# Handling groups in pairs in the second layer's attention pass, and dividing the final layer norm among three engines

A Trainium2 kernel in raw Bass, reviewed for correctness before it was run.

## The reference

~~~python
import numpy as np
import jax
import jax.numpy as jnp
def _softmax(x, axis=-1):
    return jax.nn.softmax(x, axis=axis)
def _gelu(x):
    return jax.nn.gelu(x, approximate=True)
def _silu(x):
    return jax.nn.silu(x)
def _sigmoid(x):
    return jax.nn.sigmoid(x)
def _layernorm(x, axis=-1, eps=1e-05):
    m = jnp.mean(x, axis=axis, keepdims=True)
    v = jnp.var(x, axis=axis, keepdims=True)
    return (x - m) / jnp.sqrt(v + eps)
def _scatter_add(tgt, idx, src, axis=0):
    return tgt.at[idx].add(src)
def _segment_sum(src, seg, n):
    return jax.ops.segment_sum(src, seg, n)
kernel_name = 'mk_gnn_resnorm_d2_gnn_r8_3cdf98'
def setup_inputs(seed: int=0):
    np.random.seed(seed)
    _w = jnp.asarray
    def _rec_inputs():
        import jax
        import jax.numpy as jnp
        _gk = jax.random.key(seed)
        x = -0.0003713 + 1 * jax.random.normal(jax.random.fold_in(_gk, 1), (12500, 256), jnp.float32)
        src = jax.random.randint(jax.random.fold_in(_gk, 2), (200000,), 0, 12500, jnp.int32)
        dst = jax.random.randint(jax.random.fold_in(_gk, 3), (200000,), 0, 12500, jnp.int32)
        _o = jnp.argsort(dst, stable=True)
        src = src[_o]
        dst = dst[_o]
        edge_type_64 = jax.random.randint(jax.random.fold_in(_gk, 12), (200000,), 0, 64, jnp.int32)
        return (x, src, dst, edge_type_64)
    x, src, dst, edge_type_64 = _rec_inputs()
    def _L0_gnn_setup():
        import jax, jax.numpy as jnp
        import numpy as np
        N_NODES = 6250
        N_EDGES = 62500
        IN_DIM = 256
        HID = 64
        HEADS = 4
        N_REL = 64
        key = jax.random.key(seed)
        ks = jax.random.split(key, 16)
        s = 0.02
        return {'node_features': jax.random.normal(ks[0], (N_NODES, IN_DIM), jnp.float32), 'edge_index': jax.random.randint(ks[1], (2, N_EDGES), 0, N_NODES, jnp.int32), 'edge_relations': jax.random.randint(ks[2], (N_EDGES,), 0, N_REL, jnp.int32), 'query_emb': jax.random.normal(ks[3], (IN_DIM,), jnp.float32), 'Wq': jax.random.normal(ks[4], (IN_DIM, HID * HEADS), jnp.float32) * s, 'bq': jnp.zeros((HID * HEADS,), jnp.float32), 'Wk': jax.random.normal(ks[5], (IN_DIM, HID * HEADS), jnp.float32) * s, 'bk': jnp.zeros((HID * HEADS,), jnp.float32), 'Wv': jax.random.normal(ks[6], (IN_DIM, HID * HEADS), jnp.float32) * s, 'bv': jnp.zeros((HID * HEADS,), jnp.float32), 'rel_w': jax.random.normal(ks[7], (N_REL, HID), jnp.float32) * s, 'Wo': jax.random.normal(ks[8], (HID * HEADS, IN_DIM), jnp.float32) * s, 'bo': jnp.zeros((IN_DIM,), jnp.float32), 'gamma': jnp.ones((IN_DIM,), jnp.float32), 'beta': jnp.zeros((IN_DIM,), jnp.float32)}
    _L0_gnn_all = _L0_gnn_setup()
    _L0_gnn_in = {k: v for k, v in _L0_gnn_all.items() if k in ('query_emb', 'Wq', 'bq', 'Wk', 'bk', 'Wv', 'bv', 'rel_w', 'Wo', 'bo', 'gamma', 'beta')}
    del _L0_gnn_all
    def _L1_gnn_setup():
        import jax, jax.numpy as jnp
        import numpy as np
        N = 1250
        E = 40000
        D = 256
        key = jax.random.key(seed)
        ks = jax.random.split(key, 10)
        s = 1.0 / np.sqrt(D)
        return {'x0': jax.random.normal(ks[0], (N, D), jnp.float32), 'edge_index': jax.random.randint(ks[1], (2, E), 0, N, jnp.int32), 'W1': jax.random.normal(ks[2], (D, D), jnp.float32) * s, 'b1': jax.random.normal(ks[3], (D,), jnp.float32) * s, 'W2': jax.random.normal(ks[4], (D, D), jnp.float32) * s, 'b2': jax.random.normal(ks[5], (D,), jnp.float32) * s, 'wa1': jax.random.normal(ks[6], (D,), jnp.float32) * s, 'ba1': jax.random.normal(ks[7], (1,), jnp.float32) * s, 'wa2': jax.random.normal(ks[8], (D,), jnp.float32) * s, 'ba2': jax.random.normal(ks[9], (1,), jnp.float32) * s}
    _L1_gnn_all = _L1_gnn_setup()
    _L1_gnn_in = {k: v for k, v in _L1_gnn_all.items() if k in ('W1', 'b1', 'W2', 'b2', 'wa1', 'ba1', 'wa2', 'ba2')}
    del _L1_gnn_all
    return {'x': x, 'src': src, 'dst': dst, 'edge_type_64': edge_type_64, 'L0_gnn_query_emb': _L0_gnn_in['query_emb'], 'L0_gnn_Wq': _L0_gnn_in['Wq'], 'L0_gnn_bq': _L0_gnn_in['bq'], 'L0_gnn_Wk': _L0_gnn_in['Wk'], 'L0_gnn_bk': _L0_gnn_in['bk'], 'L0_gnn_Wv': _L0_gnn_in['Wv'], 'L0_gnn_bv': _L0_gnn_in['bv'], 'L0_gnn_rel_w': _L0_gnn_in['rel_w'], 'L0_gnn_Wo': _L0_gnn_in['Wo'], 'L0_gnn_bo': _L0_gnn_in['bo'], 'L0_gnn_gamma': _L0_gnn_in['gamma'], 'L0_gnn_beta': _L0_gnn_in['beta'], 'L1_gnn_W1': _L1_gnn_in['W1'], 'L1_gnn_b1': _L1_gnn_in['b1'], 'L1_gnn_W2': _L1_gnn_in['W2'], 'L1_gnn_b2': _L1_gnn_in['b2'], 'L1_gnn_wa1': _L1_gnn_in['wa1'], 'L1_gnn_ba1': _L1_gnn_in['ba1'], 'L1_gnn_wa2': _L1_gnn_in['wa2'], 'L1_gnn_ba2': _L1_gnn_in['ba2']}
def reference(x, src, dst, edge_type_64, L0_gnn_query_emb, L0_gnn_Wq, L0_gnn_bq, L0_gnn_Wk, L0_gnn_bk, L0_gnn_Wv, L0_gnn_bv, L0_gnn_rel_w, L0_gnn_Wo, L0_gnn_bo, L0_gnn_gamma, L0_gnn_beta, L1_gnn_W1, L1_gnn_b1, L1_gnn_W2, L1_gnn_b2, L1_gnn_wa1, L1_gnn_ba1, L1_gnn_wa2, L1_gnn_ba2):
    import jax
    import jax.numpy as jnp
    def _L0_gnn_ref(node_features, edge_index, edge_relations, query_emb, Wq, bq, Wk, bk, Wv, bv, rel_w, Wo, bo, gamma, beta):
        import jax, jax.numpy as jnp
        import numpy as np
        N_NODES = 6250
        N_EDGES = 62500
        IN_DIM = 256
        HID = 64
        HEADS = 4
        N_REL = 64
        N = node_features.shape[0]
        D = rel_w.shape[1]
        H = Wq.shape[1] // D
        enh = node_features + 0.1 * query_emb[None, :]
        Q = (enh @ Wq + bq).reshape(N, H, D)
        K = (enh @ Wk + bk).reshape(N, H, D)
        V = (enh @ Wv + bv).reshape(N, H, D)
        src, dst = (edge_index[0], edge_index[1])
        rel = rel_w[edge_relations]
        mod_k = K[src] + 0.2 * rel[:, None, :]
        scores = jnp.einsum('ehd,ehd->eh', Q[dst], mod_k) / D ** 0.5
        seg_max = jax.ops.segment_max(scores, dst, num_segments=N)
        ex = jnp.exp(scores - seg_max[dst])
        denom = jax.ops.segment_sum(ex, dst, num_segments=N)
        w = ex / denom[dst]
        agg = jax.ops.segment_sum(w[:, :, None] * V[src], dst, num_segments=N)
        deg = jax.ops.segment_sum(jnp.ones((src.shape[0],), jnp.float32), dst, num_segments=N)
        msgs = jnp.where(deg[:, None, None] > 0, agg, V)
        out = msgs.reshape(N, H * D) @ Wo + bo
        x = out + node_features
        mu = jnp.mean(x, axis=-1, keepdims=True)
        var = jnp.var(x, axis=-1, keepdims=True)
        return (x - mu) / jnp.sqrt(var + 1e-05) * gamma + beta
    def _L1_gnn_ref(x0, edge_index, W1, b1, W2, b2, wa1, ba1, wa2, ba2):
        import jax, jax.numpy as jnp
        import numpy as np
        N = 1250
        E = 40000
        D = 256
        n = x0.shape[0]
        leaky = lambda v: jax.nn.leaky_relu(v, 0.2)
        x0_i = leaky(x0 @ W1 + b1)
        x0_j = leaky(x0 @ W2 + b2)
        a1 = x0_i @ wa1 + ba1[0]
        a2 = x0_j @ wa2 + ba2[0]
        row, col = (edge_index[0], edge_index[1])
        att = jax.nn.sigmoid(a1[row] + a2[col])
        msg = att[:, None] * x0_j[col]
        out = jax.ops.segment_sum(msg, row, num_segments=n)
        return out + x0
    edge_index = jnp.stack([src, dst])
    x = _layernorm(x + _L0_gnn_ref(x, edge_index, edge_type_64, L0_gnn_query_emb, L0_gnn_Wq, L0_gnn_bq, L0_gnn_Wk, L0_gnn_bk, L0_gnn_Wv, L0_gnn_bv, L0_gnn_rel_w, L0_gnn_Wo, L0_gnn_bo, L0_gnn_gamma, L0_gnn_beta), axis=-1)
    x = _layernorm(x + _L1_gnn_ref(x, edge_index, L1_gnn_W1, L1_gnn_b1, L1_gnn_W2, L1_gnn_b2, L1_gnn_wa1, L1_gnn_ba1, L1_gnn_wa2, L1_gnn_ba2), axis=-1)
    return x
_drawn_inputs = setup_inputs
def setup_inputs(seed=0):
    import zlib
    import numpy as np
    out = dict(_drawn_inputs(seed))
    spreads = {'L0_gnn_bq': (0.0, 0.8),
     'L0_gnn_bk': (0.0, 2.0),
     'L0_gnn_bv': (0.0, 0.1),
     'L0_gnn_bo': (0.0, 0.1),
     'L0_gnn_gamma': (1.0, 0.2),
     'L0_gnn_beta': (0.0, 0.1)}
    factors = {'L0_gnn_query_emb': 5.262,
     'L0_gnn_Wq': 8.0,
     'L0_gnn_Wk': 8.0,
     'L0_gnn_Wv': 2.92,
     'L0_gnn_rel_w': 64.0,
     'L1_gnn_b1': 8.0}
    for name, (base, spread) in spreads.items():
        noise = np.random.default_rng([zlib.crc32(name.encode()), seed]).standard_normal(out[name].shape)
        drawn = base * np.exp(spread * noise) if base else spread * noise
        out[name] = jnp.asarray(drawn.astype(out[name].dtype))
    for name, factor in factors.items():
        out[name] = (out[name] * factor).astype(out[name].dtype)
    return out
~~~

## The kernel before

This version passed the check below.

Parts that the change does not touch are left out, as marked.

~~~python
import concourse.bass as bass
from concourse import mybir
from contextlib import ExitStack
fp32 = mybir.dt.float32
bf16 = mybir.dt.bfloat16
i32 = mybir.dt.int32
u8 = mybir.dt.uint8
ALU = mybir.AluOpType
ACT = mybir.ActivationFunctionType
AX = mybir.AxisListType
P = 128
N = 12500
E = 200000
D = 256
H = 4
DH = D // H
R = 64
NB = -(-N // P)
LAST_ROWS = N - (NB - 1) * P
T = -(-E // P)
U = 4
V = 4
TURN = U * V
LAG = 2
RING = 32
LANDING = RING // U
TG = -(-T // U)
LEAD = 5
ATT_RING = 8
KV_RING = 5
SPREAD = 4
PAIRS = U // 2
IDS = U + PAIRS
X_RING = 6
DEEP = 10
G = -(-(T + NB - 1) // TURN) * V
QUARTER = G // 4
S = G * U
BANKS = -(-S // 512)
C = S // P
AW = D + H
XW = D + 4
LOGN = 18
FREE = 11
F = (1 << LOGN) // P
NODE_BITS = 14
NODE_MASK = (1 << NODE_BITS) - 1
KEY_BIAS = 1 << 30
PAD_NODE = NB * P - 1
EPS = 1e-5
LOWEST = -1.0e30
# ... lines 52 to 62 left out
MERGES, MERGED_AT, MERGED_IN = plan_merges()
class Serial:
    def __init__(self, eng, sem, per_loop=0):
        self.eng, self.sem, self.per_loop, self.n, self.turn = eng, sem, per_loop, 0, 0
    def __call__(self, ins):
        self.n += 1
        ins.then_inc(self.sem, 1)
        self.eng.wait_ge(self.sem, self.turn + self.n)
    def enter(self, i, per_turn):
        self.turn, self.start, self.per = i * per_turn, self.n, per_turn
    def leave(self, turns):
        assert self.n - self.start == self.per, (self.n, self.start, self.per)
        self.n, self.turn = self.start + self.per * turns, 0
def block_pairs(eng, body):
    body(0, 0)
    body(1, 1)
# ... lines 79 to 89 left out
def early(b, n=2):
    return isinstance(b, int) and b < n
def skewed(eng, stages, step=None):
    deepest = max(lag for lag, _ in stages)
    first = -(-(deepest + 4) // 4) * 4
# ... lines 95 to 108 left out
    for i in range(last, NB + deepest):
        turn(i, i % 4)
def rows_of(b):
    return LAST_ROWS if isinstance(b, int) and b == NB - 1 else P
def blocks_of(nc, eng, places, g):
    at = (g % QUARTER) * U
    return nc.values_load_multi_w_load_instructions(
        places[g // QUARTER * 32:g // QUARTER * 32 + 1, at:at + U], engines=[eng.engine], min_val=0, max_val=NB - 1,
        skip_runtime_bounds_check_because="the merged order of tiles and blocks ends at the last block")[1]
def slots_of(nc, eng, slots, g):
    at = (g % QUARTER) * U
    return nc.values_load_multi_w_load_instructions(
        slots[g // QUARTER * 32:g // QUARTER * 32 + 1, at:at + U], engines=[eng.engine], min_val=0, max_val=RING - 1,
        skip_runtime_bounds_check_because="the numbers were cut to the ring's size")[1]
def gnn_kernel(nc, x, src, dst, edge_type, query, wq, bq, wk, bk, wv, bv, rel_w, wo, bo, gamma, beta,
               w1, b1, w2, b2, wa1, ba1, wa2, ba2, out):
    with ExitStack() as ctx:
        def sb(name, shape, dt=fp32):
            return ctx.enter_context(nc.sbuf_tensor(name, shape, dt))
        def dram(name, shape, dt=fp32):
            return nc.dram_tensor(name, shape, dt, kind="Internal").ap()
        t = {"spent": []}
# ... lines 131 to 145 left out
        with ExitStack() as layer0:
            t["other0"] = layer0.enter_context(nc.sbuf_tensor("other0", [P, S], i32))
            t["places0"] = layer0.enter_context(nc.sbuf_tensor("places0", [P, S // 4], i32))
            t["score"] = layer0.enter_context(nc.sbuf_tensor("score", [P, S * H], fp32))
            t["keys"] = [layer0.enter_context(nc.sbuf_tensor(f"keys{u}", [P, F], i32)) for u in range(2)]
            t["two_signs"] = layer0.enter_context(nc.sbuf_tensor("two_signs", [P, 8], fp32))
# ... lines 152 to 163 left out
        with ExitStack() as middle:
            t["score"] = middle.enter_context(nc.sbuf_tensor("scratch", [P, 16 * D], fp32))
# ... lines 166 to 169 left out
def project(nc, t, query, wq, bq, wk, bk, wv, bv):
    x, tab, ident, ones = t["x"], t["node_tab"], t["ident"], t["ones"]
    with ExitStack() as ctx:
        def sb(name, shape, dt=fp32):
            return ctx.enter_context(nc.sbuf_tensor(name, shape, dt))
        def pb(name, shape):
            return [ctx.enter_context(nc.psum_tensor(f"{name}{u}", shape, fp32)) for u in range(2)]
        def sem(name):
            t["spent"].append(ctx.enter_context(nc.semaphore(name)))
# ... lines 179 to 198 left out
        def _(sp):
# ... lines 200 to 209 left out
            for n, a in enumerate((bq, bk, bv)):
                sp.dma_start(b_wide[:, n * D:(n + 1) * D], a.partition_broadcast(P)).then_inc(biases_in, 16)
            sp.wait_ge(pads_set, 1)
            for n, a in enumerate((t["src"], t["dst"])):
# ... lines 214 to 224 left out
            for u in range(4):
                sp.wait_ge(kv_stored[u], 16 * len(range(u, NB, 4)))
        @block.gpsimd
        def _(pool):
# ... lines 229 to 286 left out
        def _(dve):
            pair = [keys[0][:, :].bitcast(fp32), keys[1][:, :].bitcast(fp32)]
            def sort():
# ... lines 290 to 305 left out
                for k in range(1, FREE + 1):
# ... lines 307 to 311 left out
                    else:
                        v = z[:, F // 2:F]
                    dve.wait_ge(key_step, done)
                    dve.tensor_scalar(v, v, -1.0, None, ALU.mult).then_inc(key_step, 1)
                    done += 1
                    yield
                    if k == FREE:
                        dve.wait_ge(key_step, done)
                        dve.tensor_scalar(z, z, sign[:, 0:1], None, ALU.mult).then_inc(key_step, 1)
                        done += 1
                        yield
                    for j in range(k - 1, -1, -1):
                        a, b = (v.rearrange("p (n two d) -> p n two d", two=2, d=1 << j) for v in (pair[now], pair[1 - now]))
                        dve.wait_ge(key_step, done)
                        dve.tensor_tensor(b[:, :, 0, :], a[:, :, 0, :], a[:, :, 1, :], ALU.min)
                        yield
# ... lines 328 to 331 left out
                assert now == MERGES[0][1]
                dve.wait_ge(key_step, done)
            sorting = sort()
            dve.wait_ge(biases_in, 3 * 16)
            dve.wait_ge(bias_ready, 1)
            for b in range(NB):
# ... lines 338 to 344 left out
                dve.scalar_tensor_tensor(tab[:, b * AW:b * AW + D], ps_q[b % 2][:, :], float(DH) ** -0.5, b_wide[:, 0:D],
                                         ALU.mult, ALU.add).then_inc(q_kept, 1)
                if b >= 6 and b % 3:
                    next(sorting, None)
# ... lines 349 to 351 left out
def build_steps(nc, t, layer):
    with ExitStack() as ctx:
        def sb(name, shape, dt=fp32):
            return ctx.enter_context(nc.sbuf_tensor(f"{name}_{layer}", shape, dt))
        def sem(name):
            t["spent"].append(ctx.enter_context(nc.semaphore(f"{name}_{layer}")))
# ... lines 358 to 374 left out
        ps_tile = ctx.enter_context(nc.psum_tensor(f"ps_tile_{layer}", [P, BANKS * 4, P], fp32))
        ps_val = [ctx.enter_context(nc.psum_tensor(f"ps_val{k}_{layer}", [P, 4, P], fp32)) for k in range(BANKS)]
# ... lines 377 to 391 left out
        def _(sp):
# ... lines 393 to 405 left out
            sp.wait_ge(nodes_set, 1)
            sp.dma_start(t["local0_in"], local[:, :]).then_inc(stored, 16)
            by_chunk = t["what_rows"].rearrange("(c g) h k e -> g c h k e", g=P // U)
            sp.wait_ge(what_copied, 1)
            for half in range(2):
                for k in range(U):
                    sp.dma_start(by_chunk[:, :, half, k, :], turned_what[k::U, 0, :, :]).then_inc(stored, 16)
            sp.wait_ge(what_copied, 2)
            for half in range(2):
                for j in range(PAIRS):
                    sp.dma_start(by_chunk[:, :, half, U + j, :], turned_what[2 * j + half::U, 1, :, :]).then_inc(stored, 16)
            sp.wait_ge(stored, (1 + 2 * IDS) * 16)
        @block.gpsimd
        def _(pool):
# ... lines 420 to 437 left out
        def _(act):
# ... lines 439 to 442 left out
            for n, (v, chunks) in enumerate(fills):
                if v > 0:
                    into = what[:, 1, :] if v == 2 else other
                    act.wait_ge(val_ready, n + 1)
                    nc.scalar.copy(into[:, chunks[0] * P:(chunks[-1] + 1) * P].rearrange("p (c s) -> p c s", s=P),
                                   ps_val[n % BANKS][:, 0:len(chunks), :]).then_inc(val_left[n % BANKS], 1)
            for k in range(BANKS):
                act.wait_ge(val_left[k], len(range(k, len(fills), BANKS)))
# ... lines 451 to 532 left out
def edge_scores(nc, t, rel_w):
    with ExitStack() as ctx:
        def sb(name, shape, dt=fp32):
            return ctx.enter_context(nc.sbuf_tensor(name, shape, dt))
        def pb(name, shape, dt=fp32):
            return ctx.enter_context(nc.psum_tensor(name, shape, dt))
        def sem(name):
            t["spent"].append(ctx.enter_context(nc.semaphore(name)))
# ... lines 541 to 551 left out
        rows_in, rows_used = [nc.alloc_semaphore(name=f"s_rows_in{u}") for u in range(KV_RING)], sem("s_rows_used")
# ... lines 553 to 718 left out
def softmax_numerators(nc, t):
    with ExitStack() as ctx:
        def sb(name, shape, dt=fp32):
            return ctx.enter_context(nc.sbuf_tensor(name, shape, dt))
        def sem(name):
            t["spent"].append(ctx.enter_context(nc.semaphore(name)))
            return t["spent"][-1]
        W = S * H
# ... lines 727 to 743 left out
        ps_y = [ctx.enter_context(nc.psum_tensor(f"ps_y{u}", [P, H, P], fp32)) for u in range(2)]
        ps_rows = ctx.enter_context(nc.psum_tensor("ps_rows", [P, 4 * 512], fp32))
        ps_carry = ctx.enter_context(nc.psum_tensor("ps_carry", [P, 2, C, H], fp32))
# ... lines 747 to 896 left out
def aggregate(nc, t):
    with ExitStack() as ctx:
        def sb(name, shape, dt=fp32):
            return ctx.enter_context(nc.sbuf_tensor(name, shape, dt))
        def sem(name):
            return ctx.enter_context(nc.semaphore(name))
# ... lines 903 to 906 left out
        ps_sum = [ctx.enter_context(nc.psum_tensor(f"ps_sum{u}", [P, U, 512], fp32)) for u in range(2)]
# ... lines 908 to 922 left out
        def _(pool):
            for spent in t["spent"]:
                pool.sem_clear(spent)
            for g in range(G):
                pool.wait_ge(rows_in[g % DEEP], 16 * (g // DEEP + 1))
                weight = t["score"][:, g * U * H:(g + 1) * U * H].rearrange("p (k h) -> p k h", h=H)
                by_head = terms[g % DEEP][:, :, 0:D].rearrange("p k (h d) -> p k h d", h=H)
                nc.gpsimd.tensor_tensor(by_head, by_head, weight.unsqueeze(3).broadcast_to([P, U, H, DH]), ALU.mult).then_inc(weighed, 1)
        @block.scalar
        def _(act):
            def measure(g):
                if g >= 3:
                    act.wait_ge(hot_ready, g - 2)
# ... lines 936 to 939 left out
            def put_weights(g):
                if g >= DEEP:
                    act.wait_ge(summed, g - DEEP + 1)
                nc.scalar.copy(terms[g % DEEP][:, :, D:AW],
                               t["score"][:, g * U * H:(g + 1) * U * H].rearrange("p (k h) -> p k h", h=H)).then_inc(weights_put, 1)
            def encode(g):
                if g >= 4:
                    act.wait_ge(summed, g - 3)
                act.wait_ge(far_ready, g + 1)
                nc.scalar.activation(hot[g % 4][:, 0:by_act(g), :], far[g % 3][:, 0:by_act(g), :], ACT.Relu, scale=-1.0, bias=t["ones"][:, 0:1]).then_inc(hot_ready, 1)
            measure(0)
            for g in range(G):
# ... lines 952 to 956 left out
        def _(dve):
# ... lines 958 to 962 left out
            def encode_last(g):
                at = g * U + U - 1
                if g >= 4:
                    dve.wait_ge(summed, g - 3)
                dve.tensor_scalar(hot[g % 4][:, U - 1, :], ps_iota, t["local0"][:, at:at + 1], None, ALU.is_equal).then_inc(last_hot, 1)
            dve.tensor_copy(ps_iota, t["iota"][:, :]).then_inc(iota_put, 1)
            dve.wait_ge(iota_put, 1)
# ... lines 970 to 972 left out
            for g in range(G):
                for k, acc in enumerate(sums):
                    if g * U + k:
                        dve.wait_ge(added, g * U + k)
                    if k == 0:
                        dve.wait_ge(summed, g + 1)
                    dve.tensor_tensor(acc, acc, ps_sum[g % 2][:, k, 0:AW], ALU.add).then_inc(added, 1)
                    if k == 0 and g % 2 and g + 4 < G:
                        encode_last(g + 4)
# ... lines 982 to 986 left out
        def _(pe):
            for g in range(G):
# ... lines 989 to 995 left out
                for k in range(U):
                    last = nc.tensor.matmul(ps_sum[g % 2][:, k, 0:AW], hot[g % 4][:, k, :], terms[g % DEEP][:, k, :],
                                            start=True, stop=True)
                last.then_inc(summed, 1)
def update_nodes(nc, t, wo, bo, gamma, beta, w1, b1, w2, b2, wa1, ba1, wa2, ba2):
    with ExitStack() as ctx:
        def sb(name, shape, dt=fp32):
            return ctx.enter_context(nc.sbuf_tensor(name, shape, dt))
        def ring(name, shape, n=4):
            return [sb(f"{name}{u}", shape) for u in range(n)]
        def pb(name, shape):
            return [ctx.enter_context(nc.psum_tensor(f"{name}{u}", shape, fp32)) for u in range(2)]
        def sem(name):
            return ctx.enter_context(nc.semaphore(name))
# ... lines 1010 to 1025 left out
        weights_in, pads_set, b_parts_in, pool_step = sem("n_weights_in"), sem("xj_pads_set"), nc.alloc_semaphore(name="n_b_parts_in"), sem("pool_step6")
# ... lines 1027 to 1039 left out
        def _(sp):
# ... lines 1041 to 1056 left out
            for n, a in (("gamma", gamma), ("beta", beta), ("wa1", wa1), ("wa2", wa2)):
                sp.dma_start(wide[n][:, :], a.partition_broadcast(P)).then_inc(weights_in, 16)
            for k, (w, a) in enumerate(((w1, ba1), (w2, ba2))):
                sp.dma_start(w_12[:, :, k * D:(k + 1) * D], w.rearrange("(c p) n -> p c n", p=P)).then_inc(weights_in, 16)
                sp.dma_start(ba[:, k:k + 1], a.partition_broadcast(P)).then_inc(weights_in, 16)
            for i in range(1, NB + 12):
                if live(i - 12):
                    b = i - 12
                    r = rows_of(b)
                    sp.wait_ge(xj_ready, b + 1)
                    sp.dma_start(t["xj_rows"][b * P:b * P + r, :], hx[b % 4][0:r, D:D + XW]).then_inc(xj_stored[b % 4], 16)
                if live(i) and i >= 3:
                    load_v(i)
                    load_x(i)
            for u in range(4):
                sp.wait_ge(xj_stored[u], 16 * len(range(u, NB, 4)))
        @block.gpsimd
        def _(pool):
            step = Serial(pool, pool_step)
            for u in range(4):
                nc.gpsimd.memset(hx[u][:, 2 * D:D + XW], 0.0).then_inc(pads_set, 1)
            nc.gpsimd.memset(eps[:, :], EPS).then_inc(pads_set, 1)
            pool.wait_ge(biases_in, 3 * 16)
# ... lines 1080 to 1083 left out
            for b in range(NB):
                if b >= 4:
                    pool.wait_ge(x1_ready, b - 3)
                pool.wait_ge(y_normed, b + 1)
                nc.gpsimd.tensor_tensor(z[b % 4], y[b % 4], wide["gamma"][:, :], ALU.mult).then_inc(z_scaled, 1)
                pool.wait_ge(z_scaled, b + 1)
                nc.gpsimd.tensor_tensor(z[b % 4], z[b % 4], wide["beta"][:, :], ALU.add).then_inc(z_moved, 1)
# ... lines 1091 to 1093 left out
        def _(act):
            act.wait_ge(pads_set, 5)
            def fifth(b):
                act.wait_ge(h_ready, b + 1)
                if b >= 4:
                    act.wait_ge(xj_ready, b - 3)
                    act.wait_ge(xj_stored[b % 4], 16 * (b // 4))
                nc.scalar.activation(hx[b % 4][:, 0:2 * D], ps_h[b % 2][:, :], ACT.Copy, scale=0.2).then_inc(fifth_ready, 1)
            def copy_x1_t(b):
                act.wait_ge(x1_turned, b + 1)
# ... lines 1104 to 1106 left out
            def root_z(b):
                act.wait_ge(z_var, b + 1)
                nc.scalar.activation(small[b % 8][:, 18:19], small[b % 8][:, 15:16], ACT.Sqrt, bias=eps[:, 0:1]).then_inc(z_std, 1)
            def double(b):
                act.wait_ge(x1_ready, b + 1)
                nc.scalar.activation(tab[:, b * AW:b * AW + D], x1[b % 4], ACT.Copy, scale=2.0).then_inc(doubled, 1)
            def root_y(b):
                act.wait_ge(y_var, b + 1)
                nc.scalar.activation(small[b % 8][:, 16:17], small[b % 8][:, 13:14], ACT.Sqrt, bias=eps[:, 0:1]).then_inc(y_std, 1)
            def copy_msg_t(b):
                act.wait_ge(msg_turned, b + 1)
# ... lines 1118 to 1137 left out
        def _(pe):
            def project_x1(b):
# ... lines 1140 to 1144 left out
                for c in range(2):
                    nc.tensor.matmul(ps_h[b % 2][:, :], x1_t[b % 4][:, c, :], w_12[:, c, :], start=(c == 0), stop=False)
                nc.tensor.matmul(ps_h[b % 2][:, :], ones_h[0:3, :], b_parts[:, D:3 * D], start=False, stop=True).then_inc(h_ready, 1)
            def turn_x1(b):
                pe.wait_ge(x1_ready, b + 1)
# ... lines 1150 to 1154 left out
            def project_msg(b):
# ... lines 1156 to 1161 left out
                for c in range(2):
                    nc.tensor.matmul(ps_o[b % 2][:, :], msg_t[b % 4][:, c, :], w_o[:, c, :], start=(c == 0), stop=False)
                nc.tensor.matmul(ps_o[b % 2][:, :], ones_h[0:3, :], b_parts[:, 0:D], start=False, stop=True).then_inc(o_ready, 1)
            def turn_msg(b):
                pe.wait_ge(msg_ready, b + 1)
# ... lines 1167 to 1176 left out
        def _(dve):
            den = slots[:, :, D:AW]
            dve.tensor_scalar(alone[:, :].unsqueeze(2), den[:, :, 0:1], 0.0, None, ALU.is_equal).then_inc(over_ready, 1)
            dve.tensor_scalar(over[:, :, :], den, 0.5, None, ALU.max).then_inc(over_ready, 1)
            dve.wait_ge(over_ready, 2)
            dve.reciprocal(over[:, :, :], over[:, :, :]).then_inc(over_ready, 1)
            dve.wait_ge(over_ready, 3)
            dve.wait_ge(pads_set, 5)
            def leak(b):
# ... lines 1186 to 1200 left out
            def z_spread(b):
                dve.wait_ge(z_ready, b + 1)
                dve.bn_stats(small[b % 8][:, 6:12], z[b % 4]).then_inc(z_stats, 1)
            def divide(b):
                if b >= 4:
                    dve.wait_ge(msg_turned, b - 3)
                dve.tensor_tensor(msg[b % 4].rearrange("p (h d) -> p h d", h=H), tab[:, b * AW:b * AW + D].rearrange("p (h d) -> p h d", h=H),
                                  over[:, b, :].unsqueeze(2).broadcast_to([P, H, DH]), ALU.mult).then_inc(divided, 1)
            def invert_z(b):
                dve.wait_ge(z_std, b + 1)
                dve.reciprocal(small[b % 8][:, 19:20], small[b % 8][:, 18:19]).then_inc(z_over, 1)
            def invert_y(b):
                dve.wait_ge(y_std, b + 1)
                dve.reciprocal(small[b % 8][:, 17:18], small[b % 8][:, 16:17]).then_inc(y_over, 1)
            def y_spread(b):
                dve.wait_ge(y_ready, b + 1)
                dve.bn_stats(small[b % 8][:, 0:6], y[b % 4]).then_inc(y_stats, 1)
            def z_variance(b):
                dve.wait_ge(z_stats, b + 1)
                dve.bn_aggr(small[b % 8][:, 14:16], small[b % 8][:, 6:12]).then_inc(z_var, 1)
            def row_sum2(b):
                dve.wait_ge(a1_ready, b + 1)
# ... lines 1223 to 1233 left out
            def y_variance(b):
                dve.wait_ge(y_stats, b + 1)
                dve.bn_aggr(small[b % 8][:, 12:14], small[b % 8][:, 0:6]).then_inc(y_var, 1)
            def fill_alone(b):
                dve.wait_ge(divided, b + 1)
                dve.wait_ge(v_loaded[b % 4], 16 * (b // 4 + 1))
                dve.scalar_tensor_tensor(msg[b % 4], v_in[b % 4][:, :], alone[:, b:b + 1], msg[b % 4], ALU.mult, ALU.add).then_inc(msg_ready, 1)
            for i in range(NB + 10):
                for lag, work in ((9, leak), (2, add_x), (6, invert_z), (3, invert_y), (5, z_spread), (0, divide), (9, row_sum1), (6, shift_z),
# ... lines 1243 to 1247 left out
            dve.wait_ge(xj_ready, NB)
def attend(nc, t):
    with ExitStack() as ctx:
        def sb(name, shape, dt=fp32):
            return ctx.enter_context(nc.sbuf_tensor(name, shape, dt))
        def sem(name):
            return ctx.enter_context(nc.semaphore(name))
        tab = t["node_tab"]
        rows = sb("t_rows", [P, RING * XW])
        slots, needs = sb("t_slots", [P, S // 4], i32), sb("t_needs", [P, S // 16], i32)
        ends_at, ends_diag, ends = sb("t_ends_at", [P, C]), sb("t_ends_diag", [P, C, P // U]), sb("t_ends", [1, C * P // U], i32)
        att = [sb(f"t_att{u}", [P, U, P]) for u in range(ATT_RING)]
        a1_stage, a1_steps = sb("t_a1_stage", [NB, P]), sb("t_a1_steps", [P, C, P])
        ps_sum = [ctx.enter_context(nc.psum_tensor(f"ps_xsum{u}", [P, U, D], fp32)) for u in range(4)]
        ps_a1 = ps_sum[3][0:NB, 0, 0:P]
        ps_ends = ps_sum[2][0:1, 0:2, :].rearrange("p k e -> p (k e)")[:, 0:C * P // U]
        ps_steps = [ps_sum[u][:, :, :].rearrange("p k (two e) -> p (k two) e", e=P) for u in range(2)]
        halves = ((0, 8), (8, C))
        rows_in, a1_in = [sem(f"t_rows_in{u}") for u in range(LANDING)], [sem(f"t_a1_in{u}") for u in range(ATT_RING)]
        a1_turned, a1_staged, a1_spread, a1_copied, a1_stored = (sem(f"t_a1_{n}") for n in ("turned", "staged", "spread", "copied", "stored"))
        att_ready, hot_att_ready, summed, added = sem("att_ready"), sem("hot_att_ready"), sem("t_summed"), sem("t_added")
        landed, freed, table_step = sem("t_landed"), sem("t_freed"), sem("t_table_step")
        slots_set, needs_set, ends_spread, ends_summed, ends_set = (sem(f"t_{n}") for n in ("slots_set", "needs_set", "ends_spread", "ends_summed", "ends_set"))
        block = ctx.enter_context(nc.Block())
        @block.sync
        def _(sp):
            for n, (lo, hi) in enumerate(halves):
                sp.wait_ge(a1_copied, n + 1)
                sp.dma_start(t["a1_rows"][lo * P:hi * P, :].rearrange("(c p) e -> p c e", p=P), a1_steps[:, lo:hi, :]).then_inc(a1_stored, 16)
            sp.wait_ge(a1_stored, 2 * 16)
            sp.wait_ge(ends_set, 1)
            for j in range(TG):
                sp.wait_ge(rows_in[j % LANDING], 16 * U * (j // LANDING + 1))
                sp.sem_inc(landed, 1)
                if 0 <= j - 4 < TG - LANDING:
                    end = sp.value_load(ends[0:1, j - 4:j - 3], min_val=U, max_val=S)
                    sp.wait_ge(summed, end)
                    sp.sem_inc(freed, 1)
        @block.gpsimd
        def _(pool):
            for j in range(TG):
                if j >= LANDING:
                    pool.wait_ge(freed, j - LANDING + 1)
                for tile in range(j * U, (j + 1) * U):
                    at = tile % RING * XW
                    pool.indirect_dma_start(out=rows[:, at:at + XW], out_offset=None, in_=t["xj_rows"],
                                            in_offset=bass.IndirectOffsetOnAxis(ap=t["other1"][:, tile:tile + 1], axis=0))\
                        .then_inc(rows_in[j % LANDING], 16)
        @block.scalar
        def _(act):
            act.wait_ge(a1_turned, 1)
            nc.scalar.copy(a1_stage[:, :], ps_a1).then_inc(a1_staged, 1)
            for n, (lo, hi) in enumerate(halves):
                act.wait_ge(a1_spread, n + 1)
                nc.scalar.copy(a1_steps[:, lo:hi, :], ps_steps[n][:, 0:hi - lo, :]).then_inc(a1_copied, 1)
            def load_a1(g):
                if g >= ATT_RING:
                    act.wait_ge(summed, (g - ATT_RING + 1) * U)
                act.dma_start(att[g % ATT_RING][:, :, :].rearrange("p k e -> p (k e)"),
                              t["a1_rows"][g * U:(g + 1) * U, :].rearrange("k e -> (k e)").partition_broadcast(P)).then_inc(a1_in[g % ATT_RING], 16)
            act.wait_ge(a1_stored, 2 * 16)
            for g in range(LEAD):
                load_a1(g)
            act.wait_ge(slots_set, 1)
            act.wait_ge(needs_set, 1)
            for g in range(G):
                if g + LEAD < G:
                    load_a1(g + LEAD)
                at = g % QUARTER
                need = act.value_load(needs[g // QUARTER * 32:g // QUARTER * 32 + 1, at:at + 1], min_val=1, max_val=TG)
                a2 = [rows[:, bass.ds(slot * XW + D, 1)] for slot in slots_of(nc, act, slots, g)]
                for column in a2:
                    act.lower_ap(column)
                act.wait_ge(a1_in[g % ATT_RING], 16 * (g // ATT_RING + 1))
                act.wait_ge(landed, need)
                for k in range(U):
                    last = nc.scalar.activation(att[g % ATT_RING][:, k, :], att[g % ATT_RING][:, k, :], ACT.Sigmoid,
                                                bias=a2[k])
                last.then_inc(att_ready, 1)
        @block.vector
        def _(dve):
            step = Serial(dve, table_step)
            step(dve.tensor_tensor(slots[:, :], t["step_id"][:, :], t["places1"][:, :], ALU.subtract))
            step(dve.tensor_scalar(needs[:, :], slots[:, U - 1::U], 2, None, ALU.logical_shift_right))
            dve.tensor_scalar(needs[:, :], needs[:, :], TG - 1, 1, ALU.min, ALU.add).then_inc(needs_set, 1)
            dve.tensor_scalar(slots[:, :], slots[:, :], RING - 1, None, ALU.bitwise_and).then_inc(slots_set, 1)
            step(dve.tensor_tensor(ends_at[:, :], t["tile_end1"][:, :, 1], t["tile_base"][:, :], ALU.add))
            dve.tensor_tensor(ends_diag[:, :, :], t["ident"][:, U - 1::U].unsqueeze(1).broadcast_to([P, C, P // U]),
                              ends_at[:, :].unsqueeze(2).broadcast_to([P, C, P // U]), ALU.mult).then_inc(ends_spread, 1)
            dve.wait_ge(ends_summed, 1)
            dve.tensor_copy(ends[:, :], ps_ends).then_inc(ends_set, 1)
            def weigh(g, k):
                if k == 0:
                    dve.wait_ge(att_ready, g + 1)
                w = att[g % ATT_RING][:, k, :]
                dve.scalar_tensor_tensor(w, t["iota"][:, :], t["local1"][:, g * U + k:g * U + k + 1], w, ALU.is_equal, ALU.mult)\
                    .then_inc(hot_att_ready, 1)
            def sums_of(g):
                sums = [tab[:, bass.ds(block * AW, D)] for block in blocks_of(nc, dve, t["places1"], g)]
                for acc in sums:
                    dve.lower_ap(acc)
                return sums
            def add(g, k, acc):
                if k % 2 == 0:
                    dve.wait_ge(summed, g * U + k + 2)
                if g * U + k:
                    dve.wait_ge(added, g * U + k)
                dve.tensor_tensor(acc, acc, ps_sum[g % 4][:, k, :], ALU.add).then_inc(added, 1)
            for g in range(G + 3):
                if g >= 3:
                    sums = sums_of(g - 3)
                for k in range(U):
                    if g < G:
                        weigh(g, k)
                    if g >= 3:
                        add(g - 3, k, sums[k])
            dve.wait_ge(added, G * U)
        @block.tensor
        def _(pe):
            nc.tensor.transpose(ps_a1, t["a1_tab"][:, :], t["ident"][:, :]).then_inc(a1_turned, 1)
            pe.wait_ge(a1_staged, 1)
            for n, (lo, hi) in enumerate(halves):
                for c in range(lo, hi):
                    last = nc.tensor.matmul(ps_steps[n][:, c - lo, :], t["block_hot"][0:NB, c * P:(c + 1) * P], a1_stage[:, :], start=True, stop=True)
                last.then_inc(a1_spread, 1)
            pe.wait_ge(ends_spread, 1)
            nc.tensor.matmul(ps_ends, t["ones"][:, 0:1], ends_diag[:, :, :], start=True, stop=True).then_inc(ends_summed, 1)
            pe.wait_ge(a1_copied, 2)
            pe.wait_ge(ends_set, 1)
            pe.wait_ge(slots_set, 1)
            for g in range(G):
                xj = [rows[:, bass.ds(slot * XW, D)] for slot in slots_of(nc, pe, slots, g)]
                for row in xj:
                    pe.lower_ap(row)
                for k in range(U):
                    if g >= 4 and k % 2 == 0:
                        pe.wait_ge(added, (g - 4) * U + k + 2)
                    pe.wait_ge(hot_att_ready, g * U + k + 1)
                    nc.tensor.matmul(ps_sum[g % 4][:, k, :], att[g % ATT_RING][:, k, :], xj[k], start=True, stop=True)\
                        .then_inc(summed, 1)
def finish(nc, t):
    with ExitStack() as ctx:
        def sem(name):
            return ctx.enter_context(nc.semaphore(name))
        tab = t["node_tab"]
        y = [ctx.enter_context(nc.sbuf_tensor(f"f_y{u}", [P, D], fp32)) for u in range(8)]
        small = [ctx.enter_context(nc.sbuf_tensor(f"f_small{u}", [P, 16], fp32)) for u in range(8)]
        eps, eps_set = ctx.enter_context(nc.sbuf_tensor("f_eps", [P, 1], fp32)), sem("f_eps_set")
        stored = [sem(f"f_stored{u}") for u in range(8)]
        spread, var_ready, std_ready, over_ready, normed = (sem(f"f_{n}") for n in ("spread", "var", "std", "over", "normed"))
        block = ctx.enter_context(nc.Block())
        def live(b):
            return 0 <= b < NB
        @block.sync
        def _(sp):
            for b in range(0, NB, 2):
                sp.wait_ge(normed, b + 1)
                r = rows_of(b)
                sp.dma_start(t["out"][b * P:b * P + r, :], y[b % 8][0:r, :]).then_inc(stored[b % 8], 16)
            for u in range(0, 8, 2):
                sp.wait_ge(stored[u], 16 * len(range(u, NB, 8)))
        @block.scalar
        def _(act):
            act.wait_ge(eps_set, 1)
            def root(b):
                act.wait_ge(var_ready, b + 1)
                nc.scalar.activation(small[b % 8][:, 8:9], small[b % 8][:, 7:8], ACT.Sqrt, bias=eps[:, 0:1]).then_inc(std_ready, 1)
            def store(b):
                if b % 2:
                    act.wait_ge(normed, b + 1)
                    r = rows_of(b)
                    act.dma_start(t["out"][b * P:b * P + r, :], y[b % 8][0:r, :]).then_inc(stored[b % 8], 16)
            for i in range(NB + 3):
                for lag, work in ((0, root), (3, store)):
                    if live(i - lag):
                        work(i - lag)
            for u in range(1, 8, 2):
                act.wait_ge(stored[u], 16 * len(range(u, NB, 8)))
        @block.vector
        def _(dve):
            dve.memset(eps[:, :], EPS).then_inc(eps_set, 1)
            def measure(b):
                dve.bn_stats(small[b % 8][:, 0:6], tab[:, b * AW:b * AW + D]).then_inc(spread, 1)
            def invert(b):
                dve.wait_ge(std_ready, b + 1)
                dve.reciprocal(small[b % 8][:, 9:10], small[b % 8][:, 8:9]).then_inc(over_ready, 1)
            def normalise(b):
                dve.wait_ge(over_ready, b + 1)
                if b >= 8:
                    dve.wait_ge(stored[b % 8], 16 * (b // 8))
                dve.tensor_scalar(y[b % 8][:, :], tab[:, b * AW:b * AW + D], small[b % 8][:, 6:7], small[b % 8][:, 9:10],
                                  ALU.subtract, ALU.mult).then_inc(normed, 1)
            def variance(b):
                dve.wait_ge(spread, b + 1)
                dve.bn_aggr(small[b % 8][:, 6:8], small[b % 8][:, 0:6]).then_inc(var_ready, 1)
            for i in range(NB + 2):
                for lag, work in ((2, invert), (0, measure), (2, normalise), (0, variance)):
                    if live(i - lag):
                        work(i - lag)
            dve.wait_ge(normed, NB)
_INS = ["x", "src", "dst", "edge_type_64", "L0_gnn_query_emb", "L0_gnn_Wq", "L0_gnn_bq", "L0_gnn_Wk", "L0_gnn_bk",
        "L0_gnn_Wv", "L0_gnn_bv", "L0_gnn_rel_w", "L0_gnn_Wo", "L0_gnn_bo", "L0_gnn_gamma", "L0_gnn_beta",
        "L1_gnn_W1", "L1_gnn_b1", "L1_gnn_W2", "L1_gnn_b2", "L1_gnn_wa1", "L1_gnn_ba1", "L1_gnn_wa2", "L1_gnn_ba2"]
def kernel(**inputs):
    import numpy as _np
    import concourse.bacc as _bacc
    from concourse.bass_utils import run_bass_kernel_spmd as _run
    nc = _bacc.Bacc("TRN2", target_bir_lowering=False, num_devices=1)
    arrays, args = {}, []
    for name in _INS:
        a = _np.ascontiguousarray(inputs[name])
        arrays[f"in_{name}"] = a
        args.append(nc.dram_tensor(f"in_{name}", a.shape, mybir.dt.from_np(a.dtype), kind="ExternalInput").ap())
    out = nc.dram_tensor("out", (N, D), fp32, kind="ExternalOutput").ap()
# ... lines 1462 to 1465 left out
~~~

## The change

In `attend`, two groups of four steps now share one DMA of `a1` rows, one `need` load and wait, and one eight-value register load on ScalarE, VectorE and TensorE, so the fixed cost of each load is paid half as often. The attention ring keeps its bytes, arranged as four pair buffers whose halves the other engines still index by group. In `finish`, normalising moves off VectorE: ScalarE takes even blocks as `Identity(scale*x + bias)` with a shift prepared by GpSimd, GpSimd takes odd blocks itself, and SP issues every output store.

~~~diff
--- before.py
+++ after.py
@@ -24,10 +24,10 @@
 LAG = 2
 RING = 32
 LANDING = RING // U
 TG = -(-T // U)
-LEAD = 5
 ATT_RING = 8
+A1_RING = ATT_RING // 2
 KV_RING = 5
 SPREAD = 4
 PAIRS = U // 2
 IDS = U + PAIRS
@@ -117,9 +117,9 @@
         skip_runtime_bounds_check_because="the merged order of tiles and blocks ends at the last block")[1]
 def slots_of(nc, eng, slots, g):
     at = (g % QUARTER) * U
     return nc.values_load_multi_w_load_instructions(
-        slots[g // QUARTER * 32:g // QUARTER * 32 + 1, at:at + U], engines=[eng.engine], min_val=0, max_val=RING - 1,
+        slots[g // QUARTER * 32:g // QUARTER * 32 + 1, at:at + 2 * U], engines=[eng.engine], min_val=0, max_val=RING - 1,
         skip_runtime_bounds_check_because="the numbers were cut to the ring's size")[1]
 def gnn_kernel(nc, x, src, dst, edge_type, query, wq, bq, wk, bk, wv, bv, rel_w, wo, bo, gamma, beta,
                w1, b1, w2, b2, wa1, ba1, wa2, ba2, out):
     with ExitStack() as ctx:
@@ -1253,18 +1253,19 @@
         def sem(name):
             return ctx.enter_context(nc.semaphore(name))
         tab = t["node_tab"]
         rows = sb("t_rows", [P, RING * XW])
-        slots, needs = sb("t_slots", [P, S // 4], i32), sb("t_needs", [P, S // 16], i32)
+        slots, needs = sb("t_slots", [P, S // 4], i32), sb("t_needs", [P, S // 32], i32)
         ends_at, ends_diag, ends = sb("t_ends_at", [P, C]), sb("t_ends_diag", [P, C, P // U]), sb("t_ends", [1, C * P // U], i32)
-        att = [sb(f"t_att{u}", [P, U, P]) for u in range(ATT_RING)]
+        att_pairs = [sb(f"t_att{u}", [P, 2 * U, P]) for u in range(A1_RING)]
+        att = [att_pairs[u // 2][:, u % 2 * U:(u % 2 + 1) * U, :] for u in range(ATT_RING)]
         a1_stage, a1_steps = sb("t_a1_stage", [NB, P]), sb("t_a1_steps", [P, C, P])
         ps_sum = [ctx.enter_context(nc.psum_tensor(f"ps_xsum{u}", [P, U, D], fp32)) for u in range(4)]
         ps_a1 = ps_sum[3][0:NB, 0, 0:P]
         ps_ends = ps_sum[2][0:1, 0:2, :].rearrange("p k e -> p (k e)")[:, 0:C * P // U]
         ps_steps = [ps_sum[u][:, :, :].rearrange("p k (two e) -> p (k two) e", e=P) for u in range(2)]
         halves = ((0, 8), (8, C))
-        rows_in, a1_in = [sem(f"t_rows_in{u}") for u in range(LANDING)], [sem(f"t_a1_in{u}") for u in range(ATT_RING)]
+        rows_in, a1_in = [sem(f"t_rows_in{u}") for u in range(LANDING)], [sem(f"t_a1_in{u}") for u in range(A1_RING)]
         a1_turned, a1_staged, a1_spread, a1_copied, a1_stored = (sem(f"t_a1_{n}") for n in ("turned", "staged", "spread", "copied", "stored"))
         att_ready, hot_att_ready, summed, added = sem("att_ready"), sem("hot_att_ready"), sem("t_summed"), sem("t_added")
         landed, freed, table_step = sem("t_landed"), sem("t_freed"), sem("t_table_step")
         slots_set, needs_set, ends_spread, ends_summed, ends_set = (sem(f"t_{n}") for n in ("slots_set", "needs_set", "ends_spread", "ends_summed", "ends_set"))
@@ -1299,37 +1300,39 @@
             nc.scalar.copy(a1_stage[:, :], ps_a1).then_inc(a1_staged, 1)
             for n, (lo, hi) in enumerate(halves):
                 act.wait_ge(a1_spread, n + 1)
                 nc.scalar.copy(a1_steps[:, lo:hi, :], ps_steps[n][:, 0:hi - lo, :]).then_inc(a1_copied, 1)
-            def load_a1(g):
-                if g >= ATT_RING:
-                    act.wait_ge(summed, (g - ATT_RING + 1) * U)
-                act.dma_start(att[g % ATT_RING][:, :, :].rearrange("p k e -> p (k e)"),
-                              t["a1_rows"][g * U:(g + 1) * U, :].rearrange("k e -> (k e)").partition_broadcast(P)).then_inc(a1_in[g % ATT_RING], 16)
+            def load_a1(n):
+                if n >= A1_RING:
+                    act.wait_ge(summed, 2 * (n - A1_RING + 1) * U)
+                act.dma_start(att_pairs[n % A1_RING][:, :, :].rearrange("p k e -> p (k e)"),
+                              t["a1_rows"][2 * n * U:2 * (n + 1) * U, :].rearrange("k e -> (k e)").partition_broadcast(P))\
+                    .then_inc(a1_in[n % A1_RING], 16)
             act.wait_ge(a1_stored, 2 * 16)
-            for g in range(LEAD):
-                load_a1(g)
+            for n in range(A1_RING - 1):
+                load_a1(n)
             act.wait_ge(slots_set, 1)
             act.wait_ge(needs_set, 1)
-            for g in range(G):
-                if g + LEAD < G:
-                    load_a1(g + LEAD)
-                at = g % QUARTER
-                need = act.value_load(needs[g // QUARTER * 32:g // QUARTER * 32 + 1, at:at + 1], min_val=1, max_val=TG)
-                a2 = [rows[:, bass.ds(slot * XW + D, 1)] for slot in slots_of(nc, act, slots, g)]
+            for n in range(G // 2):
+                at = n % (QUARTER // 2)
+                quarter = n // (QUARTER // 2) * 32
+                need = act.value_load(needs[quarter:quarter + 1, at:at + 1], min_val=1, max_val=TG)
+                a2 = [rows[:, bass.ds(slot * XW + D, 1)] for slot in slots_of(nc, act, slots, 2 * n)]
                 for column in a2:
                     act.lower_ap(column)
-                act.wait_ge(a1_in[g % ATT_RING], 16 * (g // ATT_RING + 1))
+                act.wait_ge(a1_in[n % A1_RING], 16 * (n // A1_RING + 1))
                 act.wait_ge(landed, need)
-                for k in range(U):
-                    last = nc.scalar.activation(att[g % ATT_RING][:, k, :], att[g % ATT_RING][:, k, :], ACT.Sigmoid,
-                                                bias=a2[k])
-                last.then_inc(att_ready, 1)
+                for k in range(2 * U):
+                    done = nc.scalar.activation(att_pairs[n % A1_RING][:, k, :], att_pairs[n % A1_RING][:, k, :], ACT.Sigmoid, bias=a2[k])
+                    if k % U == U - 1:
+                        done.then_inc(att_ready, 1)
+                if n + A1_RING - 1 < G // 2:
+                    load_a1(n + A1_RING - 1)
         @block.vector
         def _(dve):
             step = Serial(dve, table_step)
             step(dve.tensor_tensor(slots[:, :], t["step_id"][:, :], t["places1"][:, :], ALU.subtract))
-            step(dve.tensor_scalar(needs[:, :], slots[:, U - 1::U], 2, None, ALU.logical_shift_right))
+            step(dve.tensor_scalar(needs[:, :], slots[:, 2 * U - 1::2 * U], 2, None, ALU.logical_shift_right))
             dve.tensor_scalar(needs[:, :], needs[:, :], TG - 1, 1, ALU.min, ALU.add).then_inc(needs_set, 1)
             dve.tensor_scalar(slots[:, :], slots[:, :], RING - 1, None, ALU.bitwise_and).then_inc(slots_set, 1)
             step(dve.tensor_tensor(ends_at[:, :], t["tile_end1"][:, :, 1], t["tile_base"][:, :], ALU.add))
             dve.tensor_tensor(ends_diag[:, :, :], t["ident"][:, U - 1::U].unsqueeze(1).broadcast_to([P, C, P // U]),
@@ -1342,9 +1345,13 @@
                 w = att[g % ATT_RING][:, k, :]
                 dve.scalar_tensor_tensor(w, t["iota"][:, :], t["local1"][:, g * U + k:g * U + k + 1], w, ALU.is_equal, ALU.mult)\
                     .then_inc(hot_att_ready, 1)
             def sums_of(g):
-                sums = [tab[:, bass.ds(block * AW, D)] for block in blocks_of(nc, dve, t["places1"], g)]
+                at = g % QUARTER * U
+                blocks = nc.values_load_multi_w_load_instructions(
+                    t["places1"][g // QUARTER * 32:g // QUARTER * 32 + 1, at:at + 2 * U], engines=[dve.engine], min_val=0, max_val=NB - 1,
+                    skip_runtime_bounds_check_because="the merged order of tiles and blocks ends at the last block")[1]
+                sums = [tab[:, bass.ds(block * AW, D)] for block in blocks]
                 for acc in sums:
                     dve.lower_ap(acc)
                 return sums
             def add(g, k, acc):
@@ -1353,15 +1360,15 @@
                 if g * U + k:
                     dve.wait_ge(added, g * U + k)
                 dve.tensor_tensor(acc, acc, ps_sum[g % 4][:, k, :], ALU.add).then_inc(added, 1)
             for g in range(G + 3):
-                if g >= 3:
+                if g >= 3 and (g - 3) % 2 == 0:
                     sums = sums_of(g - 3)
                 for k in range(U):
                     if g < G:
                         weigh(g, k)
                     if g >= 3:
-                        add(g - 3, k, sums[k])
+                        add(g - 3, k, sums[(g - 3) % 2 * U + k])
             dve.wait_ge(added, G * U)
         @block.tensor
         def _(pe):
             nc.tensor.transpose(ps_a1, t["a1_tab"][:, :], t["ident"][:, :]).then_inc(a1_turned, 1)
@@ -1375,16 +1382,17 @@
             pe.wait_ge(a1_copied, 2)
             pe.wait_ge(ends_set, 1)
             pe.wait_ge(slots_set, 1)
             for g in range(G):
-                xj = [rows[:, bass.ds(slot * XW, D)] for slot in slots_of(nc, pe, slots, g)]
-                for row in xj:
-                    pe.lower_ap(row)
+                if g % 2 == 0:
+                    xj = [rows[:, bass.ds(slot * XW, D)] for slot in slots_of(nc, pe, slots, g)]
+                    for row in xj:
+                        pe.lower_ap(row)
                 for k in range(U):
                     if g >= 4 and k % 2 == 0:
                         pe.wait_ge(added, (g - 4) * U + k + 2)
                     pe.wait_ge(hot_att_ready, g * U + k + 1)
-                    nc.tensor.matmul(ps_sum[g % 4][:, k, :], att[g % ATT_RING][:, k, :], xj[k], start=True, stop=True)\
+                    nc.tensor.matmul(ps_sum[g % 4][:, k, :], att[g % ATT_RING][:, k, :], xj[g % 2 * U + k], start=True, stop=True)\
                         .then_inc(summed, 1)
 def finish(nc, t):
     with ExitStack() as ctx:
         def sem(name):
@@ -1393,59 +1401,74 @@
         y = [ctx.enter_context(nc.sbuf_tensor(f"f_y{u}", [P, D], fp32)) for u in range(8)]
         small = [ctx.enter_context(nc.sbuf_tensor(f"f_small{u}", [P, 16], fp32)) for u in range(8)]
         eps, eps_set = ctx.enter_context(nc.sbuf_tensor("f_eps", [P, 1], fp32)), sem("f_eps_set")
         stored = [sem(f"f_stored{u}") for u in range(8)]
-        spread, var_ready, std_ready, over_ready, normed = (sem(f"f_{n}") for n in ("spread", "var", "std", "over", "normed"))
+        spread, var_ready, std_ready, over_ready, shifted = (sem(f"f_{n}") for n in ("spread", "var", "std", "over", "shifted"))
+        even_normed, odd_normed = sem("f_even_normed"), sem("f_odd_normed")
         block = ctx.enter_context(nc.Block())
         def live(b):
             return 0 <= b < NB
         @block.sync
         def _(sp):
-            for b in range(0, NB, 2):
-                sp.wait_ge(normed, b + 1)
+            for b in range(NB):
+                sp.wait_ge(odd_normed if b % 2 else even_normed, b // 2 + 1)
                 r = rows_of(b)
                 sp.dma_start(t["out"][b * P:b * P + r, :], y[b % 8][0:r, :]).then_inc(stored[b % 8], 16)
-            for u in range(0, 8, 2):
+            for u in range(8):
                 sp.wait_ge(stored[u], 16 * len(range(u, NB, 8)))
+        @block.gpsimd
+        def _(pool):
+            def shift(b):
+                pool.wait_ge(over_ready, b + 1)
+                nc.gpsimd.tensor_scalar(small[b % 8][:, 10:11], small[b % 8][:, 6:7], small[b % 8][:, 9:10], -1.0, ALU.mult, ALU.mult)\
+                    .then_inc(shifted, 1)
+            def normalise(b):
+                pool.wait_ge(over_ready, b + 1)
+                if b >= 8:
+                    pool.wait_ge(stored[b % 8], 16 * (b // 8))
+                nc.gpsimd.tensor_scalar(y[b % 8][:, :], tab[:, b * AW:b * AW + D], small[b % 8][:, 6:7], small[b % 8][:, 9:10],
+                                        ALU.subtract, ALU.mult).then_inc(odd_normed, 1)
+            for b in range(NB):
+                if b % 2:
+                    normalise(b)
+                else:
+                    shift(b)
         @block.scalar
         def _(act):
             act.wait_ge(eps_set, 1)
             def root(b):
                 act.wait_ge(var_ready, b + 1)
                 nc.scalar.activation(small[b % 8][:, 8:9], small[b % 8][:, 7:8], ACT.Sqrt, bias=eps[:, 0:1]).then_inc(std_ready, 1)
-            def store(b):
-                if b % 2:
-                    act.wait_ge(normed, b + 1)
-                    r = rows_of(b)
-                    act.dma_start(t["out"][b * P:b * P + r, :], y[b % 8][0:r, :]).then_inc(stored[b % 8], 16)
+            def normalise(b):
+                if b % 2 == 0:
+                    act.wait_ge(shifted, b // 2 + 1)
+                    if b >= 8:
+                        act.wait_ge(stored[b % 8], 16 * (b // 8))
+                    nc.scalar.activation(y[b % 8][:, :], tab[:, b * AW:b * AW + D], ACT.Identity, scale=small[b % 8][:, 9:10],
+                                         bias=small[b % 8][:, 10:11]).then_inc(even_normed, 1)
             for i in range(NB + 3):
-                for lag, work in ((0, root), (3, store)):
+                for lag, work in ((0, root), (3, normalise)):
                     if live(i - lag):
                         work(i - lag)
-            for u in range(1, 8, 2):
-                act.wait_ge(stored[u], 16 * len(range(u, NB, 8)))
         @block.vector
         def _(dve):
             dve.memset(eps[:, :], EPS).then_inc(eps_set, 1)
             def measure(b):
+                if b >= 8 and b % 2:
+                    dve.wait_ge(odd_normed, b // 2 - 3)
+                elif b >= 8:
+                    dve.wait_ge(even_normed, b // 2 - 3)
                 dve.bn_stats(small[b % 8][:, 0:6], tab[:, b * AW:b * AW + D]).then_inc(spread, 1)
             def invert(b):
                 dve.wait_ge(std_ready, b + 1)
                 dve.reciprocal(small[b % 8][:, 9:10], small[b % 8][:, 8:9]).then_inc(over_ready, 1)
-            def normalise(b):
-                dve.wait_ge(over_ready, b + 1)
-                if b >= 8:
-                    dve.wait_ge(stored[b % 8], 16 * (b // 8))
-                dve.tensor_scalar(y[b % 8][:, :], tab[:, b * AW:b * AW + D], small[b % 8][:, 6:7], small[b % 8][:, 9:10],
-                                  ALU.subtract, ALU.mult).then_inc(normed, 1)
             def variance(b):
                 dve.wait_ge(spread, b + 1)
                 dve.bn_aggr(small[b % 8][:, 6:8], small[b % 8][:, 0:6]).then_inc(var_ready, 1)
             for i in range(NB + 2):
-                for lag, work in ((2, invert), (0, measure), (2, normalise), (0, variance)):
+                for lag, work in ((2, invert), (0, measure), (0, variance)):
                     if live(i - lag):
                         work(i - lag)
-            dve.wait_ge(normed, NB)
 _INS = ["x", "src", "dst", "edge_type_64", "L0_gnn_query_emb", "L0_gnn_Wq", "L0_gnn_bq", "L0_gnn_Wk", "L0_gnn_bk",
         "L0_gnn_Wv", "L0_gnn_bv", "L0_gnn_rel_w", "L0_gnn_Wo", "L0_gnn_bo", "L0_gnn_gamma", "L0_gnn_beta",
         "L1_gnn_W1", "L1_gnn_b1", "L1_gnn_W2", "L1_gnn_b2", "L1_gnn_wa1", "L1_gnn_ba1", "L1_gnn_wa2", "L1_gnn_ba2"]
 def kernel(**inputs):
~~~

## The check

The check is the build for the chip, then a run in the instruction-level simulator with its race detector on. The run must end, and the outputs must be finite and agree with the reference within bounds. The ways it can end:

A. it passes
B. a data race: two accesses to the same memory (SBUF, PSUM or DRAM) that nothing orders, a PSUM bank conflict among them
C. a semaphore race: a wait that different increments can meet, or an increment or clear that is not ordered with a wait and can change what the wait sees
D. deadlock or hang: instructions wait on each other for ever, whether the build finds the cycle, the simulator stops, or the run times out
E. NaN or inf turns up in an output or on the way
F. wrong values: finite, but they differ from the reference by more than the check allows
G. a read of memory that was never written or still holds another tile's data, or an access out of bounds
H. the build refuses the kernel: no space, an operand or instruction that the hardware rules do not allow, or a check of the builder such as low-precision accumulation
I. the chip stops the program with an error

## The review, before the run

Constants: NB=98, T=1563, TG=391, G=416, QUARTER=104, S=1664, C=13, A1_RING=4.

**Indices.**
- `slots_of` now reads `at:at + 2 * U`. It is called only with even g, so the last slice in a row is 408:416 of 416 columns.
- `sums_of` runs only for even g-3 and has the same limit. QUARTER is even, so no pair straddles a quarter.
- `needs` has S//32 = 52 columns. `slots[:, 2 * U - 1::2 * U]` yields 52, and n%52 with row n//52*32 matches group 2n.
- The tile number (step minus block) never falls along the order, so the pair's last step gives its largest need.
- Padding steps reach tile 1566. They read ring slots 27 to 30: the last gather writes slot 27, and 28 to 30 were written earlier and are not overwritten at the end.

**Attention ring.**
- `load_a1(n)` waits for `summed >= 8*(n-3)`, which means every matmul of pair n-4 is done. Those matmuls follow `hot_att_ready`, which follows `att_ready`, so the ScalarE and VectorE accesses are covered too.
- In the loop, load n+3 refills the buffer of pair n-1 and waits for `summed >= 8n`.
- Each `a1_in` semaphore has one DMA in flight, and the wait `16 * (n // A1_RING + 1)` fits.
- `att_ready` rises at k=3 and k=7: 2*208 = 416 increments against waits up to 416.

**Deadlock in `attend`.**
- After pair n, ScalarE waits for group 2n-1 to be summed. TensorE then needs the weights of group 2n-1 (VectorE iteration 2n-1) and the additions of group 2n-5 (iteration 2n-2). Neither needs pair n+1.
- Row ring: SP at j has raised `landed` to j+1 and waits for the end of group j-4. The pair holding that group's last tile, 4j-13, reaches at most tile 4j-6, in group j-2. It needs `landed` = j-1, so there is slack of two groups.
- From the other side, a pair that needs group q contains no tile below 4q-7. Group q-5 therefore lies in earlier pairs, and SP can move on.
- `freed` still follows `summed`. The extra columns ScalarE reads in a pair belong to the same or later tiles.

**PSUM.** `ps_sum` keeps its four buffers of two banks. The two-step `added` and `summed` waits are unchanged, so no bank is shared at one time. `xj[g % 2 * U + k]` and `sums[(g - 3) % 2 * U + k]` select the correct half.

**`finish`: ordering of `small`.**
- `measure(b)` waits for the parity's count `b//2 - 3`, which is exactly block b-8 (b=8 and b=9 both wait for 1).
- The ScalarE path to that count runs through `shifted`, so it also covers GpSimd's read of the mean.
- Overwrites of columns 0:6, 6:8, 8, 9 and 10 all follow that wait, directly or through `var_ready`, `std_ready` and `over_ready`.
- ScalarE reads column 9 after `shifted`, which follows `over_ready`.

**`finish`: counts and progress.**
- `shifted` and `even_normed` reach 49, and so does `odd_normed`. SP waits for `b // 2 + 1`, at most 49.
- Both writers wait `16 * (b // 8)` on `stored` before reusing `y[b % 8]`.
- ScalarE reaches `normalise(i-8)` at iteration i-5, before `root(i)`, so VectorE's wait in `measure(i)` is met.
- SP waits for all eight `stored` semaphores, which covers the removed final VectorE wait.

**Numerics.** over*x - mean*over equals (x - mean)*over. The scale and bias are legal [P,1] operands: the Trainium skill's page "ScalarE: Activation LUTs" allows both as per-partition pointers. GpSimd touches only SBUF here. Padded rows are computed as before and not stored.

**Other.** SBUF use is unchanged. `attend` uses four semaphores fewer and `finish` two more. `LEAD` and `slots_of` appear only in `attend` in the code shown.

**Least trusted:** the eight-value loads followed by eight `lower_ap` calls. They double the live registers on three engines, and eight stay live across two groups on VectorE and TensorE. Nothing shown gives a limit, but eight addresses plus temporaries is modest. Hidden callers of `slots_of` would be the next concern. `blocks_of` was left alone and copied inline while `slots_of` was widened in place, which suggests that only `blocks_of` has other callers.

Chances: A 82%, B 4%, C 2%, D 3%, E 1%, F 2%, G 1%, H 4%, I 1%.

Forecast: A

## The result

The version passed the check. It also gave the right result on a Trainium2 chip.

## Why

**Attention buffers.** `load_a1(n + A1_RING - 1)` runs after pair n's activations and refills the buffer of pair n-1. Its wait is `act.wait_ge(summed, 2 * (n - A1_RING + 1) * U)`. With n+3 in place of n this is 8n, the number of steps in pairs 0 to n-1. A matmul of those pairs follows `hot_att_ready`, and that follows `att_ready`, so ScalarE, VectorE and TensorE have all finished with the buffer. Dropping the factor 2 would ask for only 4n steps, and the DMA could overwrite weights not yet read (not run).

Each `a1_in` semaphore has at most one DMA in flight. The next load on it comes four pairs later, behind the `summed` wait, so `16 * (n // A1_RING + 1)` is reached only when pair n's transfer has landed.

**Counts and halves.** VectorE still waits for `att_ready` at g + 1, up to 416. The line `if k % U == U - 1` gives two increments in each of 208 pairs, which is 416. One increment per pair could give at most 208, so VectorE's waits could not all be met and the kernel would hang (not run). `att[g % 8]` is half g % 2 of pair buffer (g // 2) % 4, the buffer that ScalarE fills. VectorE loads block numbers when g - 3 is even and TensorE loads slots when g is even. Both then index with the group's parity.

**Row ring.** A pair asks for all its rows before its first activation, which could have closed a cycle with the gathers. In SP's code at trip j, `sp.sem_inc(landed, 1)` stands before `sp.wait_ge(summed, end)` for tile group j-4. That group's last tile is 4j-13. The pair that holds it reaches at most tile 4j-6, in group j-2, so it needs `landed` at j-1, and SP has already raised it to j+1.

The lag of four is what leaves room. With a lag of one, the same sum gives tile 4j+6, group j+1 and a need of j+2, above j+1. Pairing could then have hung, where a single group of four steps would not (not run).

The refill side also holds. The gather of group j waits for `freed`, which follows the sum of the last step on group j-8. Each summed step comes after the ScalarE reads of its own half.

**ScalarE's wait between pairs.** After pair n it waits for group 2n-1 to be summed. TensorE needs that group's weights and the additions of group 2n-5. VectorE issues both by its trip 2n-1, before it waits for pair n+1, so no cycle forms.

**Final norm.** `small[b % 8]` is now read by three engines. `measure(b)` waits for `even_normed` or `odd_normed` at `b // 2 - 3`, which is block b-8: both b=8 and b=9 wait for 1. The even path goes through `shifted`, so it includes GpSimd's read of the mean; the odd path is GpSimd's own instruction. Later writes to columns 6 to 10 follow through `spread`, `var_ready`, `std_ready` and `over_ready`.

Each parity has a semaphore with one incrementing engine. One shared `normed` raised by both engines could reach a count through the other engine's increment (not run).

SP stores in block order and both writers wait for `stored` before reusing `y`. ScalarE reaches `normalise(i - 8)` in its trip i-5, so VectorE's wait at trip i can be met.

**Numerics.** ScalarE computes over·x − mean·over, which equals the earlier form up to rounding. The check accepted it.

**Not settled.** The pass shows that the build found registers for eight live addresses, but not how near a limit that is. No run removed any single wait, so which waits are indispensable rests on reading the code.

## On a chip

This version also gave the right result on a Trainium2 chip, so nothing is left open for the run that was made. One right result does not show every engine or DMA timing; that other timings are safe rests on the semaphore waits in the code.

## The review in hindsight

The forecast was right. The deciding step was the row-ring arithmetic: "The pair holding that group's last tile, 4j-13, reaches at most tile 4j-6, in group j-2. It needs `landed` = j-1". It compares the larger unit of eight steps with the slack that SP's lag already gave, and it is repeated from the side of the waiting pair. The second was "exactly block b-8 (b=8 and b=9 both wait for 1)", which closes the reuse of `small` after normalising left VectorE.

One statement is slightly off: "SBUF use is unchanged." The same review counts 52 columns for `needs`, which had S // 16 = 104 before, so that tensor became smaller. Nothing hangs on it.

The place trusted least, eight live addresses on three engines, was a fair choice, because nothing in the code shown bounds the registers. The build settled it.

## What to carry to other kernels

When a change makes one engine handle a larger unit, redo three counts: increments against waits in the old unit, the reuse wait in steps, and the slack between the largest resource a unit asks for and the point where its supplier waits for consumption. The last one can show a deadlock that coarser work brings in. When a stage moves off an engine whose program order, with its waits, used to protect a small buffer, look for a new wait before the first write of each reuse of the buffer, and give each producing engine its own semaphore where a shared one could reach a count through the other engine's increment.
